# A change to a kernel

A Trainium2 kernel in Tile for eight cores. Each change is traced through the code before it is run; then its result is given, and at the end why.

## The inputs

From the reference program:

~~~python
kernel_name = 'mk_conv_preact_d2_conv_nchw256_cce28f'
~~~

The reference program's inputs, by name, type and shape, before any split over the cores:

~~~text
x: bfloat16 [4, 256, 128, 128]
L0_conv_w_conv: bfloat16 [9, 256]
L0_conv_gamma: bfloat16 [9]
L0_conv_beta: bfloat16 [9]
L1_conv_g_norm: bfloat16 [256]
L1_conv_b_norm: bfloat16 [256]
L1_conv_g_norm1: bfloat16 [64]
L1_conv_b_norm1: bfloat16 [64]
L1_conv_W_in: bfloat16 [256, 64]
L1_conv_W_conv: bfloat16 [128, 1, 4]
L1_conv_b_conv: bfloat16 [128]
L1_conv_W_xproj: bfloat16 [36, 128]
L1_conv_W_dt: bfloat16 [128, 4]
L1_conv_b_dt: bfloat16 [128]
L1_conv_A_log: bfloat16 [128, 16]
L1_conv_D_par: bfloat16 [128]
L1_conv_W_outp: bfloat16 [64, 128]
L1_conv_skip_scale: bfloat16 [1]
L1_conv_W_fc1: bfloat16 [256, 64]
L1_conv_b_fc1: bfloat16 [256]
L1_conv_W_fc2: bfloat16 [64, 256]
L1_conv_b_fc2: bfloat16 [64]
L1_conv_W_out: bfloat16 [256, 256]
L1_conv_bn_g: bfloat16 [256]
L1_conv_bn_b: bfloat16 [256]
L1_conv_bn_mean: bfloat16 [256]
L1_conv_bn_var: bfloat16 [256]
~~~

## The kernel

This version passes the check below. Parts that the changes do not touch are left out, as marked.

~~~python
from contextlib import ExitStack
import concourse.bass as bass
import concourse.tile as tile
from concourse import mybir
from concourse.masks import make_identity
F32 = mybir.dt.float32
BF16 = mybir.dt.bfloat16
ACT = mybir.ActivationFunctionType
ALU = mybir.AluOpType
AX = mybir.AxisListType
L = 16384
# ... lines 12 to 20 stand in the diff
        "x": (("core_a", "core_b"), "hbm", None, None),
        "L0_conv_w_conv": (None, "hbm"),
        "L1_conv_g_norm": h,
        "L1_conv_b_norm": h,
        "L1_conv_W_out": ("hbm", None),
        "L1_conv_bn_g": h,
        "L1_conv_bn_b": h,
        "L1_conv_bn_mean": h,
        "L1_conv_bn_var": h,
    }
def kernel(tc, ins, outs):
    nc = tc.nc
    with ExitStack() as es:
        Body(tc, nc, ins, outs[0], es).run()
class Body:
    def __init__(self, tc, nc, ins, out, es):
        self.tc, self.nc, self.ins, self.out, self.es = tc, nc, ins, out, es
    def col(self, ap, n, name, dt=F32):
        nc = self.nc
        raw = self.wk.tile([n, 1], BF16, name=name + "_r")
        nc.sync.dma_start(out=raw[:], in_=ap.unsqueeze(1))
        t = self.cp.tile([n, 1], dt, name=name)
        nc.vector.tensor_copy(t[:], raw[:])
        return t
    def transpose(self, src, m, n, dst):
        nc = self.nc
        ps = self.ps.tile([128, 128], BF16, name="tps", tag="tps")
        nc.tensor.transpose(ps[:n, :m], src, self.ident[:m, :m])
        nc.vector.tensor_copy(dst, ps[:n, :m])
    def rstd(self, out, var):
        nc = self.nc
        nc.vector.tensor_scalar(out, var, 0.0, EPS, ALU.max, ALU.add)
        nc.scalar.activation(out, out, ACT.Sqrt)
        nc.vector.reciprocal(out, out)
    def run(self):
        tc, nc, es = self.tc, self.nc, self.es
        self.cp = es.enter_context(tc.tile_pool(name="const", bufs=1))
        self.dr = es.enter_context(tc.tile_pool(name="dr", bufs=1, space=bass.MemoryType.DRAM))
        self.pid = nc.sync.partition_id()
        self.pid_v = nc.vector.partition_id()
        with ExitStack() as s2:
            self.wk = s2.enter_context(tc.tile_pool(name="wk", bufs=1))
            self.ps = s2.enter_context(
                tc.tile_pool(name="ps", bufs=2, space=bass.MemoryType.PSUM)
            )
            self.load_x()
            self.masks()
            self.layer0()
            self.weights()
            self.gn2_ln()
        self.main()
    def load_x(self):
        nc = self.nc
        self.x = self.wk.tile([128, 128, 128], BF16, name="xraw")
        for i in range(8):
            nc.sync.dma_start(
                out=self.x[:, 16 * i : 16 * i + 16, :],
                in_=self.ins["x"][0, :, 16 * i : 16 * i + 16, :],
            )
    def masks(self):
        nc, cp, wk = self.nc, self.cp, self.wk
        idf = wk.tile([128, 128], F32, name="idf")
        make_identity(nc, idf[:])
        self.ident = cp.tile([128, 128], BF16, name="ident")
        nc.vector.tensor_copy(self.ident[:], idf[:])
        gm = wk.tile([128, 16], F32, name="gm")
        nc.vector.reduce_sum(gm[:], idf[:].rearrange("p (g d) -> p g d", g=16), axis=AX.X)
        self.g8 = wk.tile([128, 16, 8], F32, name="g8")
        nc.vector.tensor_scalar_mul(
            self.g8[:], gm[:].unsqueeze(2).to_broadcast([128, 16, 8]), 1.0 / 8.0
        )
        hm = wk.tile([128, 2], F32, name="hm")
        nc.vector.reduce_sum(hm[:], idf[:].rearrange("p (s d) -> p s d", s=2), axis=AX.X)
        self.b64 = cp.tile([128, 2, 64], BF16, name="b64")
        nc.vector.tensor_scalar_mul(
            self.b64[:], hm[:].unsqueeze(2).to_broadcast([128, 2, 64]), 1.0 / 64.0
        )
        self.one16 = cp.tile([16, 128], BF16, name="one16")
        nc.vector.memset(self.one16[:], 1.0)
        self.epsc = cp.tile([128, 1], F32, name="epsc")
# ... lines 101 to 103 left out
    def group_norm_coef(self, mean, ex2, name):
        nc, wk = self.nc, self.wk
        st = wk.tile([128, 2], F32, name=name + "_st")
        nc.vector.tensor_copy(st[:, 0:1], mean)
        nc.vector.tensor_copy(st[:, 1:2], ex2)
        ps = self.ps.tile([128, 2], F32, name=name + "_ps", tag="small")
        nc.tensor.matmul(
            ps[:], self.g8[:].rearrange("p a b -> p (a b)"), st[:], start=True, stop=True
# ... lines 112 to 123 left out
    def layer0(self):
# ... lines 125 to 129 left out
        for hb in range(16):
            rows = x[:, 8 * hb : 8 * hb + 8, :]
            nc.vector.tensor_reduce(
                pool16[:, hb, :],
                rows.rearrange("p hi (wb wi) -> p wb hi wi", wi=8),
                axis=AX.XY,
                op=ALU.add,
            )
            nc.scalar.activation(
                junk[:],
                rows.rearrange("p a b -> p (a b)"),
# ... lines 141 to 153 left out
        nc.vector.tensor_scalar(
            xp[:], pool16[:].rearrange("p a b -> p (a b)"), r64[:], t[:], ALU.mult, ALU.add
# ... lines 156 to 165 left out
        every = wk.tile([128, 8, 18], F32, name="sg_every")
        with tc.collective(
            replica_groups=[list(range(8))], shared_outs=[every[:]], sems=1
        ) as cc:
            inc = cc.remote_dma_broadcast_einops(
                every[:],
# ... lines 172 to 175 left out
            cc.wait_inc(cc.sems[0], inc, acquire=[every[:]])
# ... lines 177 to 181 left out
        for i in range(8):
            nc.scalar.activation(
# ... lines 184 to 186 left out
                bias=t[:],
                scale=r[:],
            )
        ev = every[:].rearrange("p (b h) f -> p b h f", h=2)
# ... lines 191 to 194 left out
        sq = wk.tile([128, 8, 9], F32, name="sigsq")
        nc.vector.tensor_mul(sq[:], sig[:], sig[:])
        st = wk.tile([128, 2, 9], F32, name="sigst")
        nc.vector.reduce_sum(st[:, 0, :], sig[:].rearrange("p b o -> p o b"), axis=AX.X)
        nc.vector.reduce_sum(st[:, 1, :], sq[:].rearrange("p b o -> p o b"), axis=AX.X)
        ps = self.ps.tile([128, 18], F32, name="sigps", tag="small")
        nc.tensor.matmul(
            ps[:], self.ones[:], st[:].rearrange("p a b -> p (a b)"), start=True, stop=True
# ... lines 203 to 208 left out
        rs = wk.tile([128, 9], F32, name="sigrs")
        self.rstd(rs[:], var[:])
        gb = wk.tile([128, 2, 9], BF16, name="sggb")
        nc.scalar.dma_start(
            out=gb[:, 0, :], in_=self.ins["L0_conv_gamma"][:].partition_broadcast(128)
        )
        nc.scalar.dma_start(
            out=gb[:, 1, :], in_=self.ins["L0_conv_beta"][:].partition_broadcast(128)
        )
        nc.vector.tensor_mul(rs[:], rs[:], gb[:, 0, :])
        sg = wk.tile([128, 9], F32, name="sg")
        nc.vector.tensor_copy(sg[:], sig[:, bass.ds(self.pid_v, 1), :].squeeze(1))
        nc.vector.tensor_sub(sg[:], sg[:], mv[:, 0, :])
        nc.vector.tensor_mul(sg[:], sg[:], rs[:])
        nc.vector.tensor_add(sg[:], sg[:], gb[:, 1, :])
        dg = wk.tile([128, 9, 128], BF16, name="dg")
        for k in range(9):
            nc.vector.tensor_scalar_mul(dg[:, k, :], self.ident[:], sg[:, k : k + 1])
        self.x1 = self.wk.tile([128, 2, L // 2], BF16, name="x1")
        self.x1d = self.dr.tile([128, 2, L // 2], BF16, name="x1d")
        self.bn = wk.tile([128, 64, 6], F32, name="bn2")
        for j in range(32):
# ... lines 231 to 240 left out
            xo = self.x1[:, :, 256 * j : 256 * j + 256]
# ... lines 242 to 246 left out
            for par in range(2):
                nc.vector.bn_stats(self.bn[:, 2 * j + par, :], xo[:, par, :])
            if j % 4 == 3:
                sl = slice(1024 * (j // 4), 1024 * (j // 4) + 1024)
                nc.sync.dma_start(out=self.x1d[:, :, sl], in_=self.x1[:, :, sl])
    def weights(self):
        nc, cp, wk, ins = self.nc, self.cp, self.wk, self.ins
        g = lambda k: ins["L1_conv_" + k][tuple(slice(None) for _ in ins["L1_conv_" + k].shape)]
# ... lines 255 to 265 left out
        tmp = wk.tile([128, 4, 128], BF16, name="taptmp")
        for j in range(4):
            nc.vector.tensor_scalar_mul(
                tmp[:, j, :], w2[:, 0, :, :].rearrange("p a b -> p (a b)"), wcf[:, j : j + 1]
            )
            self.transpose(tmp[:, j, :], 128, 128, self.tap[:, j, :])
        self.wz = cp.tile([128, 128], BF16, name="wz")
        self.transpose(w2[:, 1, :, :].rearrange("p a b -> p (a b)"), 128, 128, self.wz[:])
        self.b_conv = self.col(g("b_conv"), 128, "b_conv")
        self.b_dt = self.col(g("b_dt"), 128, "b_dt")
# ... lines 276 to 279 left out
        self.wbc = cp.tile([128, 32], BF16, name="wbc")
        nc.vector.tensor_copy(self.wbc[:], wxT[:, 4:36])
# ... lines 282 to 285 left out
        ps = self.ps.tile([128, 128], F32, name="wps", tag="small")
        nc.tensor.matmul(ps[:], wx[0:4, :], wdT[:], start=True, stop=True)
        self.wdt = cp.tile([128, 128], BF16, name="wdt")
        nc.vector.tensor_copy(self.wdt[:], ps[:])
        al = wk.tile([128, 16], BF16, name="al")
        nc.scalar.dma_start(out=al[:], in_=g("A_log")[:, :])
        self.A = cp.tile([128, 16], F32, name="A")
        nc.scalar.activation(self.A[:], al[:], ACT.Exp)
        nc.vector.tensor_scalar_mul(self.A[:], self.A[:], -1.0)
        dp = self.col(g("D_par"), 128, "D_par")
        self.dD = cp.tile([128, 128], BF16, name="dD")
        nc.vector.tensor_scalar_mul(self.dD[:], self.ident[:], dp[:])
# ... lines 298 to 304 left out
        self.wop = cp.tile([128, 2, 128], BF16, name="wop")
        nc.vector.memset(self.wop[:], 0.0)
        for s in range(2):
            nc.vector.tensor_scalar(
                self.wop[:, s, 64 * s : 64 * s + 64], woT[:], mo[:], None, ALU.subtract
# ... lines 310 to 314 left out
        for dup in range(2):
            nc.scalar.dma_start(
                out=gb1[64 * dup : 64 * dup + 64, 0:1], in_=g("g_norm1")[:].unsqueeze(1)
            )
            nc.scalar.dma_start(
                out=gb1[64 * dup : 64 * dup + 64, 1:2], in_=g("b_norm1")[:].unsqueeze(1)
            )
            for hh in range(2):
                nc.scalar.dma_start(
                    out=f1[:, hh, dup, :], in_=g("W_fc1")[128 * hh : 128 * hh + 128, :]
# ... lines 325 to 328 left out
        for hh in range(2):
            self.transpose(
                f1[:, hh, :, :].rearrange("p a b -> p (a b)"), 128, 128, fc1r[:, hh, :]
            )
            nc.vector.tensor_scalar_mul(self.fc1[:, hh, :], fc1r[:, hh, :], g1[:])
            b = self.col(g("b_fc1")[128 * hh : 128 * hh + 128], 128, "b_fc1_%d" % hh)
            ps = self.ps.tile([128, 1], F32, name="wps", tag="small")
            nc.tensor.matmul(ps[:], fc1r[0:64, hh, :], gb1[0:64, 1:2], start=True, stop=True)
            nc.vector.tensor_add(b[:], b[:], ps[:])
            self.b_fc1.append(b)
# ... lines 339 to 342 left out
        for hh in range(2):
            for s in range(2):
                self.transpose(
                    f2[:, 128 * hh : 128 * hh + 128],
                    64,
                    128,
                    self.fc2[:, s, hh, 64 * s : 64 * s + 64],
                )
        skr = wk.tile([128, 1], BF16, name="skr")
        nc.scalar.dma_start(out=skr[:], in_=g("skip_scale")[:].partition_broadcast(128))
# ... lines 353 to 355 left out
        nc.vector.tensor_scalar_mul(self.dskip[:], self.ident[:], skf[:])
        w = wk.tile([128, 256], BF16, name="wout")
# ... lines 358 to 360 left out
        self.wout = cp.tile([128, 2, 128], BF16, name="woutT")
        for hh in range(2):
            self.transpose(
                wp[:, 2 * hh : 2 * hh + 2, :].rearrange("p a b -> p (a b)"),
                128,
                128,
                self.wout[:, hh, :],
            )
        b2 = wk.tile([128, 1], BF16, name="b2")
        for dup in range(2):
            nc.scalar.dma_start(out=b2[64 * dup : 64 * dup + 64, :], in_=g("b_fc2")[:].unsqueeze(1))
        ps = self.ps.tile([128, 1], F32, name="wps", tag="small")
        for hh in range(2):
            nc.tensor.matmul(ps[:], self.wout[:, hh, :], b2[:], start=hh == 0, stop=hh == 1)
        bg, bb = self.col(g("bn_g"), 128, "bn_g"), self.col(g("bn_b"), 128, "bn_b")
        bm, bv = self.col(g("bn_mean"), 128, "bn_mean"), self.col(g("bn_var"), 128, "bn_var")
        self.osc = cp.tile([128, 1], F32, name="osc")
        self.rstd(self.osc[:], bv[:])
        nc.vector.tensor_mul(self.osc[:], self.osc[:], bg[:])
        self.osh = cp.tile([128, 1], F32, name="osh")
        nc.vector.tensor_sub(self.osh[:], ps[:], bm[:])
        nc.vector.tensor_mul(self.osh[:], self.osh[:], self.osc[:])
        nc.vector.tensor_add(self.osh[:], self.osh[:], bb[:])
        self.lnR = cp.tile([5, 128], BF16, name="lnR")
        self.lnM = cp.tile([5, 128], BF16, name="lnM")
        nc.vector.memset(self.lnR[:], 0.0)
        nc.vector.memset(self.lnM[:], 0.0)
        for i in range(2):
            nc.scalar.dma_start(out=self.lnR[i : i + 1, :], in_=g("g_norm")[:].unsqueeze(0))
            nc.scalar.dma_start(out=self.lnM[2 + i : 3 + i, :], in_=g("g_norm")[:].unsqueeze(0))
        nc.scalar.dma_start(out=self.lnM[4:5, :], in_=g("b_norm")[:].unsqueeze(0))
    def gn2_ln(self):
        tc, nc, wk = self.tc, self.nc, self.wk
        mv = wk.tile([128, 2], F32, name="mv2")
        nc.vector.bn_aggr(mv[:], self.bn[:].rearrange("p a b -> p (a b)"))
        ex2 = wk.tile([128, 1], F32, name="ex22")
        nc.vector.tensor_mul(ex2[:], mv[:, 0:1], mv[:, 0:1])
        nc.vector.tensor_add(ex2[:], ex2[:], mv[:, 1:2])
        r, t = self.group_norm_coef(mv[:, 0:1], ex2[:], "gn2")
        self.gn2 = self.cp.tile([128, 2], F32, name="gn2rt")
        nc.vector.tensor_copy(self.gn2[:, 0:1], r[:])
        nc.vector.tensor_copy(self.gn2[:, 1:2], t[:])
        sel = wk.tile([128, 32, 32], BF16, name="selrow")
        nc.vector.memset(sel[:], 0.0)
        for j in range(32):
            nc.vector.memset(sel[:, j, j : j + 1], 1.0)
        stp = self.ps.tile([32, 2, 512], F32, name="stp", tag="stp", bufs=1)
        for j in range(32):
            par, k0 = j // 16, 512 * (j % 16)
            src = self.x1[:, par, k0 : k0 + 512]
            xg = wk.tile([128, 512], BF16, name="lnxg", bufs=3)
            dst = xg[:]
            nc.vector.tensor_scalar(dst, src, r[:], t[:], ALU.mult, ALU.add)
            sq = wk.tile([128, 512], BF16, name="lnsq", bufs=3)
            nc.scalar.activation(sq[:], src, ACT.Square, bias=t[:], scale=r[:])
            nc.tensor.matmul(stp[:, 0, :], sel[:, j, :], dst, start=j == 0, stop=j == 31)
            nc.tensor.matmul(stp[:, 1, :], sel[:, j, :], sq[:], start=j == 0, stop=j == 31)
        mine = wk.tile([32, 1024], F32, name="ln_mine")
        nc.vector.tensor_copy(mine[:], stp[:].rearrange("p a b -> p (a b)"))
        every = self.dr.tile([8, 32, 1024], F32, name="ln_every")
        with tc.collective(
            replica_groups=[list(range(8))], shared_outs=[every[:]], sems=1
        ) as cc:
            inc = cc.remote_dma_broadcast_einops(
                every[:], mine[:], remote_sem=cc.sems[0], repeat="R p f -> S R p f"
            )
            cc.wait_inc(cc.sems[0], inc, acquire=[every[:]])
        pair = wk.tile([32, 2, 1024], F32, name="ln_pair")
        self.pb = nc.sync.snap(self.pid // 2)
        nc.sync.dma_start(
            out=pair[:], in_=every[:].rearrange("(b h) p f -> b p h f", h=2)[bass.ds(self.pb, 1), :, :, :].squeeze(0)
        )
        tot = wk.tile([32, 2, 512], F32, name="ln_tot")
        nc.vector.tensor_add(tot[:].rearrange("p a b -> p (a b)"), pair[:, 0, :], pair[:, 1, :])
        nc.vector.tensor_scalar_mul(tot[:], tot[:], 1.0 / 256.0)
        var = wk.tile([32, 512], F32, name="ln_var")
        nc.vector.tensor_mul(var[:], tot[:, 0, :], tot[:, 0, :])
        nc.vector.tensor_sub(var[:], tot[:, 1, :], var[:])
        rr = wk.tile([32, 512], F32, name="ln_rr")
        self.rstd(rr[:], var[:])
        mr = wk.tile([32, 512], F32, name="ln_mr")
        nc.vector.tensor_mul(mr[:], tot[:, 0, :], rr[:])
        nc.vector.tensor_scalar_mul(mr[:], mr[:], -1.0)
        rows = wk.tile([32, 5, 512], BF16, name="ln_rows")
        for i, v in ((0, rr), (2, mr)):
            nc.vector.tensor_copy(rows[:, i, :], v[:])
            nc.vector.tensor_sub(rows[:, i + 1, :], v[:], rows[:, i, :])
        nc.vector.memset(rows[:, 4, :], 1.0)
        self.rows = self.dr.tile([5, 32, 512], BF16, name="rows_d")
        nc.sync.dma_start(out=self.rows[:].rearrange("i j f -> j i f"), in_=rows[:])
# ... lines 451 to 508 stand in the diff
            nc.vector.tensor_copy(xs[:, :, 0:2], self.xs_prev[:, :, K : K + 2])
        self.xs_prev = xs
        nc.vector.tensor_scalar(
            xs[:, :, 2:], xs[:, :, 2:], self.gn2[:, 0:1], self.gn2[:, 1:2], ALU.mult, ALU.add
        )
        for par in range(2):
# ... lines 515 to 535 stand in the diff
                    nc.tensor.matmul(
# ... lines 537 to 687 stand in the diff
                pp = slice(64 * s, 64 * s + 64)
                for hh in range(2):
                    ps = self.pm.tile([128, K], F32, name="pf1", tag="m")
                    nc.tensor.matmul(
                        ps[:], self.fc1[pp, hh, :], ymn[pp, par, :], start=True, stop=True
                    )
# ... lines 694 to 699 stand in the diff
            )
            for s in range(2):
                for hh in range(2):
                    nc.tensor.matmul(
                        ps[:], self.fc2[:, s, hh, :], hg[:, s, hh, :],
# ... lines 705 to 717 stand in the diff
        ) as cc:
            inc = cc.remote_dma_broadcast_einops(
# ... lines 720 to 745 stand in the diff
~~~

## The check

Each version is built for the chip and then run in the instruction-level simulator with its race detector on. The run must end, and the outputs must be finite and agree with the reference within bounds. A version can fail by a data race, a semaphore race, a deadlock, NaN or inf, wrong values, a read of memory that it has not written, or a refusal by the build. The simulator fills memory that was never written with NaN and refuses most reads of bytes that still belong to an earlier tile. Tile gives a tile its slot at its first write; tiles of one tag take their slots in the order in which the code first writes them, while other ready work may be reordered; a deadlock over slots is found when the kernel is built.

## Change 1, to the kernel above

~~~diff
--- before.py
+++ after.py
@@ -12,9 +12,10 @@
 T = 1024
 K = T // 2
 NCH = L // T
-GN = 4
+GN = 2
 NU = 16 // GN
 EPS = 1e-5
+LNEXP = "natural_log_exp_and_others"
 def input_shard_spec():
     h = ("hbm",)
     return {
@@ -451,58 +452,152 @@
     def main(self):
         tc, nc = self.tc, self.nc
         P = lambda name, bufs, **k: self.es.enter_context(tc.tile_pool(name=name, bufs=bufs, **k))
-        self.pre = P("pre", 3)
-        self.grp = P("grp", 2)
+        self.pre = P("pre", 2)
+        self.grp = P("grp", 4)
         self.hpool = P("hpool", 1)
         self.post = P("post", 1)
         self.drm = P("drm", 3, space=bass.MemoryType.DRAM)
         PS = bass.MemoryType.PSUM
-        self.pb_ = P("pbp", 3, space=PS)
-        self.pm = P("pm", 3, space=PS)
+        self.pb_ = P("pbp", 2, space=PS)
+        self.pm = P("pm", 2, space=PS)
         self.py = P("py", 1, space=PS)
         self.hprev = {}
         self.st = {}
         self.xs_prev = None
-        units = [(c, s, q) for c in range(NCH) for s in range(2) for q in range(NU)]
-        n = len(units)
         self.u = {}
-        pu = 2 * NU
-        with tc.manual_schedule(engines={mybir.EngineType.Activation}):
-            self.prestage(0)
+        self.units = [(c, q) for c in range(NCH) for q in range(NU)]
+        n = len(self.units)
+        with tc.manual_schedule():
+            self.load_chunk(0)
+            self.drain(self.ln_apply(0))
+            self.load_chunk(1)
+            self.drain(self.silu_block(0), self.inputs(0))
+            self.tasks = []
+            self.wait_exps = []
+            self.blocked = False
             for i in range(-3, n + 2):
-                if 0 <= i + 3 < n:
-                    self.load(units[i + 3])
-                if 0 <= i + 2 < n:
-                    self.exps(units[i + 2])
-                    self.bx(units[i + 2])
-                if 0 <= i + 1 < n:
-                    self.abx(units[i + 1])
-                if 0 <= i < n:
-                    self.scan(units[i])
-                if 0 <= i + 1 < n:
-                    self.ca(units[i + 1])
-                if 0 <= i < n:
-                    self.ho(units[i])
-                if 0 <= i - 1 < n:
-                    self.yacc(units[i - 1])
-                c, j = divmod(i, pu)
-                if j == 2 and c + 1 < NCH:
-                    self.prestage(c + 1)
-                if j == 6 and c >= 1:
-                    self.poststage(c - 1)
-                    if c > 1:
-                        self.final(c - 2)
-            self.poststage(NCH - 1)
-            self.final(NCH - 2)
-            self.final(NCH - 1)
-    def prestage(self, c):
+                self.step(i)
+            c = NCH - 1
+            self.drain(self.post_ln(c), self.gelu_block(c))
+            self.load_pair(c - 1)
+            self.load_pair(c)
+            self.drain(self.silu_block(None, c - 1), self.silu_block(None, c))
+            self.store_out(c - 1)
+            self.store_out(c)
+    def drain(self, *gens):
+        for g in gens:
+            for _ in g:
+                pass
+    def chunk_tasks(self, c):
+        more = c + 1 < NCH
+        t = {}
+        def add(slot, per, gen):
+            t.setdefault(slot, []).append((per, gen))
+        if c >= 2:
+            add(2, 1, self.call(lambda: self.load_pair(c - 2)))
+        if more:
+            add(1, 1, self.ln_apply(c + 1))
+        if c >= 1:
+            add(6, 1, self.post_ln(c - 1))
+        add(11, 3, self.act_block(self.silu_block(c + 1 if more else None, c - 2 if c >= 2 else None)))
+        if more:
+            add(17, 1, self.inputs(c + 1))
+        if c >= 1:
+            add(22, 3, self.act_block(self.gelu_block(c - 1)))
+        if more:
+            add(27, 1, self.call(lambda: self.load_chunk(c + 2) if c + 2 < NCH else None))
+        if c >= 2:
+            add(30, 1, self.call(lambda: self.store_out(c - 2)))
+        return t
+    def call(self, f):
+        f()
+        yield
+    def act_block(self, gen):
+        self.blocked = True
+        for _ in gen:
+            yield
+        self.nc.scalar.preload_act_table_set(LNEXP)
+        self.blocked = False
+        yield
+    def slot(self, i, k):
+        c, j = divmod(i, NU)
+        t = 4 * j + k
+        if 0 <= c < NCH:
+            if t == 0:
+                self.sched = self.chunk_tasks(c)
+            self.tasks += self.sched.pop(t, [])
+        live = []
+        for per, gen in self.tasks:
+            done = False
+            for _ in range(per):
+                if next(gen, self) is self:
+                    done = True
+                    break
+            if not done:
+                live.append((per, gen))
+        self.tasks = live
+        if not self.blocked:
+            for f in self.wait_exps:
+                f()
+            self.wait_exps = []
+    def step(self, i):
+        units = self.units
+        U = lambda k: units[i + k] if 0 <= i + k < len(units) else None
+        if U(3):
+            self.load(U(3), "B")
+        if U(2):
+            self.load(U(2), "C")
+        if U(-1):
+            self.hc(U(-1))
+        if U(2):
+            self.bx_pool(U(2))
+        if i == -3:
+            self.wait_exps += self.exps(units[0], "a") + self.exps(units[1], "a")
+            self.wait_exps += self.exps(units[0], "ap") + self.exps(units[1], "ap")
+            self.wait_exps += self.exps(units[2], "a")
+        ex = []
+        if i >= 0:
+            if U(2):
+                ex += self.exps(U(2), "ap")
+            if U(3):
+                ex += self.exps(U(3), "a")
+        for k in range(4):
+            if ex:
+                self.wait_exps.append(ex.pop(0))
+            if k < 3:
+                if U(0):
+                    self.bp(U(0), k + 1)
+            elif U(1):
+                self.bp(U(1), 0)
+            if U(0):
+                self.scan(U(0), k)
+            if k == 0 and U(1):
+                self.abx(U(1))
+            if k == 1 and U(2):
+                self.bx_dve(U(2))
+            if k == 2 and U(1):
+                self.ca(U(1))
+            if k == 3 and U(0):
+                self.ho(U(0))
+            if U(-1):
+                self.yacc(U(-1), k)
+            un = U(-2)
+            if un and un[1] == NU - 1 and k < 2:
+                self.yg(un[0], k)
+            self.slot(i, k)
+    def load_chunk(self, c):
         nc, pre = self.nc, self.pre
         k0 = c * K
-        rows = pre.tile([5, 2, K], BF16, name="rowsc", bufs=2)
+        rows = pre.tile([5, 2, K], BF16, name="rowsc", bufs=1)
         for par in range(2):
             nc.sync.dma_start(out=rows[:, par, :], in_=self.rows[:, 16 * par + c, :])
-        xs = pre.tile([128, 2, 2 + K], BF16, name="xs")
+        xs = pre.tile([128, 2, 2 + K], BF16, name="xs", bufs=3)
         nc.sync.dma_start(out=xs[:, :, 2:], in_=self.x1d[:, :, k0 : k0 + K])
+        self.st[c] = dict(xs=xs, rows=rows)
+    def ln_apply(self, c):
+        nc, pre = self.nc, self.pre
+        st = self.st[c]
+        xs, rows = st["xs"], st["rows"]
         if c == 0:
             nc.vector.memset(xs[:, :, 0:2], 0.0)
         else:
@@ -515,21 +610,29 @@
             v = xs[:, par, 2:]
             pr = self.pm.tile([128, K], F32, name="pr", tag="m")
             nc.tensor.matmul(pr[:], self.lnR[:], rows[:, par, :], start=True, stop=True)
-            tmp = pre.tile([128, K], F32, name="lntmp", bufs=2)
-            nc.vector.tensor_mul(tmp[:], pr[:], v)
             pmm = self.pm.tile([128, K], F32, name="pmm", tag="m")
             nc.tensor.matmul(pmm[:], self.lnM[:], rows[:, par, :], start=True, stop=True)
+            yield
+            tmp = pre.tile([128, K], F32, name="lntmp", bufs=1)
+            nc.vector.tensor_mul(tmp[:], pr[:], v)
             nc.vector.tensor_add(v, pmm[:], tmp[:])
-        st = self.st[c] = dict(xs=xs)
-        taps = (
-            ((1, 2), (0, 1), (1, 1), (0, 0)),
-            ((0, 1), (1, 1), (0, 0), (1, 0)),
-        )
-        for s in range(2):
-            pp = slice(64 * s, 64 * s + 64)
-            xc = pre.tile([128, 2, K], BF16, name="xc")
-            zs = pre.tile([128, 2, K], BF16, name="zs")
-            for par in range(2):
+    def silu_block(self, c, cf=None):
+        nc, pre, post = self.nc, self.pre, self.post
+        pieces = []
+        if c is not None:
+            st = self.st[c]
+            xs = st["xs"]
+            xc = st["xc"] = pre.tile([128, 2, 2, K], BF16, name="xc")
+            zs = st["zs"] = pre.tile([128, 2, 2, K], BF16, name="zs")
+            dt = st["dt"] = pre.tile([128, 3, 2, K], BF16, name="dt")
+            bc = st["bc"] = pre.tile([32, 2, 2, K], BF16, name="bc", bufs=1)
+            bd = st["bd"] = self.drm.tile([32, 2, 2, K], BF16, name="bd")
+            taps = (
+                ((1, 2), (0, 1), (1, 1), (0, 0)),
+                ((0, 1), (1, 1), (0, 0), (1, 0)),
+            )
+            def f_xc(s, par):
+                pp = slice(64 * s, 64 * s + 64)
                 ps = self.pm.tile([128, K], F32, name="pxc", tag="m")
                 for j in range(4):
                     sp, sh = taps[par][j]
@@ -537,151 +640,131 @@
                         ps[:], self.tap[pp, j, :], xs[pp, sp, 2 - sh : 2 - sh + K],
                         start=j == 0, stop=j == 3,
                     )
-                nc.scalar.activation(xc[:, par, :], ps[:], ACT.Silu, bias=self.b_conv[:])
+                nc.scalar.activation(xc[:, s, par, :], ps[:], ACT.Silu, bias=self.b_conv[:])
+            def f_z(s, par):
+                pp = slice(64 * s, 64 * s + 64)
                 ps = self.pm.tile([128, K], F32, name="pz", tag="m")
                 nc.tensor.matmul(ps[:], self.wz[pp, :], xs[pp, par, 2:], start=True, stop=True)
-                nc.scalar.activation(zs[:, par, :], ps[:], ACT.Silu)
-            st[s] = dict(xc=xc, zs=zs)
+                nc.scalar.activation(zs[:, s, par, :], ps[:], ACT.Silu)
+            def f_bc(s, par):
+                ps = self.pm.tile([32, K], F32, name="pbc", tag="m")
+                nc.tensor.matmul(ps[:], self.wbc[:], xc[:, s, par, :], start=True, stop=True)
+                nc.scalar.copy(bc[:, s, par, :], ps[:])
+                if s == 1 and par == 1:
+                    nc.sync.dma_start(out=bd[:], in_=bc[:])
+            def f_dt(s, par):
+                ps = self.pm.tile([128, K], F32, name="pdt", tag="m")
+                nc.tensor.matmul(ps[:], self.wdt[:], xc[:, s, par, :], start=True, stop=True)
+                nc.scalar.activation(dt[:, par, s, :], ps[:], ACT.Softplus, bias=self.b_dt[:])
+        if cf is not None:
+            sl = post.tile([128, 2, K], BF16, name="sl")
+            x1 = post.tile([128, 2, K], BF16, name="x1c")
+            nc.sync.dma_start(out=x1[:], in_=self.x1d[:, :, cf * K : cf * K + K])
+            pair = self.st[cf]["pair"]
+            def f_out(par):
+                ps = self.pm.tile([128, K], F32, name="pfin", tag="m")
+                for hh in range(2):
+                    nc.tensor.matmul(
+                        ps[:], self.wout[:, hh, :], pair[:, hh, par * K : par * K + K],
+                        start=hh == 0, stop=hh == 1,
+                    )
+                nc.scalar.activation(
+                    sl[:, par, :], ps[:], ACT.Silu, bias=self.osh[:], scale=self.osc[:]
+                )
+            pieces = [(f_out, (0,)), (f_out, (1,))]
+        if c is not None:
+            sp4 = [(s, par) for s in range(2) for par in range(2)]
+            for a in sp4:
+                pieces.append((f_xc, a))
+            for a in sp4:
+                pieces.append((f_z, a))
+            z = pieces[-4:]
+            pieces = pieces[:-4]
+            xcs, pieces = pieces[-4:], pieces[:-4]
+            for a, b in zip(xcs, z):
+                pieces += [a, b]
+            for a in sp4:
+                pieces.append((f_bc, a))
+            for a in sp4:
+                pieces.append((f_dt, a))
+        for f, a in pieces:
+            f(*a)
+            yield
+        if cf is not None:
+            o = post.tile([128, K, 2], BF16, name="o")
+            nc.vector.tensor_add(o[:].rearrange("p k t -> p t k"), sl[:], x1[:])
+            every = self.drm.tile([8, 128, T], BF16, name="o_every", bufs=2)
+            self.gather(every, o[:].rearrange("p a b -> p (a b)"))
+            self.st[cf]["o_every"] = every
+            if c is None:
+                return
+    def inputs(self, c):
+        nc, pre = self.nc, self.pre
+        st = self.st[c]
+        dt, xc, bc = st["dt"], st["xc"], st["bc"]
+        u = st["u"] = pre.tile([128, 2, 2, K], BF16, name="u")
+        ucb = st["ucb"] = pre.tile([128, 2, K], BF16, name="ucb", bufs=1)
+        nc.vector.tensor_add(dt[:, 2], dt[:, 0], dt[:, 1])
+        nc.vector.tensor_mul(
+            u[:], dt[:, 0:2, :, :].rearrange("p t s k -> p s t k"), xc[:]
+        )
+        yield
         for s in range(2):
-            d = st[s]
-            dt = pre.tile([128, 3, K], BF16, name="dt")
-            u = pre.tile([128, 2, K], BF16, name="u")
-            for par in range(2):
-                ps = self.pm.tile([128, K], F32, name="pdt", tag="m")
-                nc.tensor.matmul(ps[:], self.wdt[:], d["xc"][:, par, :], start=True, stop=True)
-                nc.scalar.activation(dt[:, par, :], ps[:], ACT.Softplus, bias=self.b_dt[:])
-            nc.vector.tensor_add(dt[:, 2, :], dt[:, 0, :], dt[:, 1, :])
-            nc.vector.tensor_mul(u[:], dt[:, 0:2, :], d["xc"][:])
-            bd = self.drm.tile([32, 2, K], BF16, name="bd")
-            bc = pre.tile([32, 2, K], BF16, name="bc", bufs=2)
+            ps = self.pm.tile([16, K], F32, name="pc0", tag="m")
+            nc.tensor.matmul(ps[:], self.wbc[:, 16:32], xc[:, s, 0, :], start=True, stop=True)
             cb = pre.tile([16, K], BF16, name="cb", bufs=1)
-            for par in range(2):
-                ps = self.pm.tile([32, K], F32, name="pbc", tag="m")
-                nc.tensor.matmul(
-                    ps[:], self.wbc[:], d["xc"][:, par, :], start=True, stop=True
-                )
-                nc.scalar.copy(bc[:, par, :], ps[:])
-            nc.sync.dma_start(out=bd[:], in_=bc[:])
-            ps = self.pm.tile([16, K], F32, name="pc0", tag="m")
-            nc.tensor.matmul(ps[:], self.wbc[:, 16:32], d["xc"][:, 0, :], start=True, stop=True)
-            nc.vector.tensor_mul(cb[:], bc[0:16, 0, :], ps[:])
+            nc.vector.tensor_mul(cb[:], bc[0:16, s, 0, :], ps[:])
+            yield
             ps = self.pm.tile([128, K], F32, name="pcb", tag="m")
             nc.tensor.matmul(ps[:], self.one16[:], cb[:], start=True, stop=True)
-            ucb = pre.tile([128, K], BF16, name="ucb")
-            nc.vector.tensor_mul(ucb[:], ps[:], u[:, 0, :])
-            d.update(dt=dt, u=u, bd=bd, ucb=ucb)
-    def load(self, un):
-        nc, grp = self.nc, self.grp
-        c, s, q = un
-        bd = self.st[c][s]["bd"]
-        w = self.u[un] = {}
-        for name, r0 in (("B", GN * q), ("C", 16 + GN * q)):
-            t = w[name] = grp.tile([128, GN, 2, K], BF16, name="rep" + name, bufs=4)
-            nc.sync.dma_start(
-                out=t[:].rearrange("p n t k -> p (n t k)"),
-                in_=bd[r0 : r0 + GN, :, :]
-                .rearrange("n t k -> (n t k)")
-                .partition_broadcast(128),
-            )
-    def exps(self, un):
-        nc, grp = self.nc, self.grp
-        c, s, q = un
-        dt = self.st[c][s]["dt"]
-        w = self.u[un]
-        w["a"] = grp.tile([128, GN, 2, K], BF16, name="aeo")
-        w["ap"] = grp.tile([128, GN, K], F32, name="ap")
-        for n in range(GN):
-            sc = self.A[:, GN * q + n : GN * q + n + 1]
-            nc.scalar.activation(w["a"][:, n, :, :], dt[:, 0:2, :], ACT.Exp, scale=sc)
-            nc.scalar.activation(w["ap"][:, n, :], dt[:, 2, :], ACT.Exp, scale=sc)
-    def rep(self, t, n=GN):
-        return t.unsqueeze(1).to_broadcast([128, n, K])
-    def bx(self, un):
-        nc = self.nc
-        c, s, q = un
-        u, B = self.st[c][s]["u"], self.u[un]["B"]
-        nc.gpsimd.tensor_mul(B[:, :, 0, :], B[:, :, 0, :], self.rep(u[:, 0, :]))
-        nc.vector.tensor_mul(B[:, 1:, 1, :], B[:, 1:, 1, :], self.rep(u[:, 1, :], GN - 1))
-        nc.gpsimd.tensor_mul(B[:, 0, 1, :], B[:, 0, 1, :], u[:, 1, :])
-    def abx(self, un):
-        w = self.u[un]
-        B = w["B"]
-        self.nc.vector.tensor_mul(B[:, :, 0, :], B[:, :, 0, :], w["a"][:, :, 1, :])
-    def scan(self, un):
-        nc, grp = self.nc, self.grp
-        c, s, q = un
-        w = self.u[un]
-        h = w["h"] = grp.tile([128, GN, 2 + K], BF16, name="h", bufs=3)
-        hp = self.hprev.get((s, q))
-        if hp is None:
-            nc.vector.memset(h[:, :, 1:2], 0.0)
-        else:
-            nc.vector.tensor_copy(h[:, :, 1:2], hp[:])
-        for n in range(GN):
-            bp = self.pb_.tile([128, K], F32, name="bp")
-            nc.tensor.matmul(bp[:], self.ident[:], w["B"][:, n, 1, :], start=True, stop=False)
-            nc.tensor.matmul(bp[:], self.ident[:], w["B"][:, n, 0, :], start=False, stop=True)
-            nc.vector.tensor_tensor_scan(
-                h[:, n, 2:], w["ap"][:, n, :], bp[:], h[:, n, 1:2], ALU.mult, ALU.add
-            )
-        if c + 1 < NCH:
-            hc = self.hpool.tile([128, GN, 1], BF16, name="hc%d%d" % (s, q))
-            nc.vector.tensor_copy(hc[:], h[:, :, K + 1 : K + 2])
-            self.hprev[s, q] = hc
-    def ca(self, un):
-        w = self.u[un]
-        C = w["C"]
-        self.nc.vector.tensor_mul(C[:, :, 0, :], C[:, :, 0, :], w["a"][:, :, 0, :])
-    def ho(self, un):
-        nc = self.nc
-        w = self.u[un]
-        C, h = w["C"], w["h"]
-        nc.gpsimd.tensor_mul(C[:, :, 0, :], C[:, :, 0, :], h[:, :, 1 : 1 + K])
-        nc.vector.tensor_mul(C[:, :, 1, :], C[:, :, 1, :], h[:, :, 2:])
-    def yacc(self, un):
-        nc = self.nc
-        c, s, q = un
-        d, C = self.st[c][s], self.u.pop(un)["C"]
-        if q == 0:
-            y = d["y"] = self.py.tile([128, 2, K], F32, name="y")
-            for par in range(2):
-                nc.tensor.matmul(
-                    y[:, par, :], self.dD[:], d["xc"][:, par, :], start=True, stop=False
-                )
-            nc.tensor.matmul(y[:, 0, :], self.ident[:], d["ucb"][:], start=False, stop=False)
-        y = d["y"]
-        for n in range(GN):
-            last = q == NU - 1 and n == GN - 1
-            for par in range(2):
-                nc.tensor.matmul(
-                    y[:, par, :], self.ident[:], C[:, n, par, :], start=False, stop=last
-                )
-        if q == NU - 1:
-            yg = d["yg"] = self.pre.tile([128, 2, K], BF16, name="yg", bufs=4)
-            nc.vector.tensor_mul(yg[:], y[:], d["zs"][:])
-    def poststage(self, c):
-        tc, nc, post = self.tc, self.nc, self.post
+            yield
+            nc.vector.tensor_mul(ucb[:, s, :], ps[:], u[:, s, 0, :])
+    def post_ln(self, c):
+        nc, post = self.nc, self.post
         st = self.st[c]
-        ymn = post.tile([128, 2, K], BF16, name="ymn")
-        for par in range(2):
+        yg = st["yg"]
+        ymn = st["ymn"] = post.tile([128, 2, K], BF16, name="ymn")
+        w = {}
+        def a(par):
             ps = self.pm.tile([128, K], F32, name="pym", tag="m")
             for s in range(2):
                 nc.tensor.matmul(
-                    ps[:], self.wop[:, s, :], st[s]["yg"][:, par, :], start=s == 0, stop=s == 1
+                    ps[:], self.wop[:, s, :], yg[:, s, par, :], start=s == 0, stop=s == 1
                 )
             yc = post.tile([128, K], BF16, name="yc", bufs=2)
             nc.scalar.copy(yc[:], ps[:])
-            sq = post.tile([128, K], BF16, name="ysq", bufs=2)
+            sq = post.tile([128, K], BF16, name="ysq")
             nc.scalar.activation(sq[:], ps[:], ACT.Square)
+            w[par] = [yc, sq]
+        def b(par):
             pv = self.pm.tile([128, K], F32, name="pv", tag="m")
             nc.tensor.matmul(
-                pv[:], self.b64[:].rearrange("p a b -> p (a b)"), sq[:], start=True, stop=True
-            )
-            rs = post.tile([128, K], F32, name="yrs", bufs=2)
+                pv[:], self.b64[:].rearrange("p a b -> p (a b)"), w[par][1][:],
+                start=True, stop=True,
+            )
+            rs = post.tile([128, K], F32, name="yrs")
             nc.scalar.activation(rs[:], pv[:], ACT.Ln, bias=self.epsc[:])
             nc.scalar.activation(rs[:], rs[:], ACT.Exp, scale=-0.5)
-            nc.vector.tensor_mul(ymn[:, par, :], yc[:], rs[:])
-        xi = post.tile([128, 2, K], BF16, name="xi", bufs=2)
+            w[par].append(rs)
+        def d(par):
+            nc.vector.tensor_mul(ymn[:, par, :], w[par][0][:], w[par][2][:])
+        a(0)
+        yield
+        yield
+        b(0)
+        yield
+        a(1)
+        d(0)
+        yield
+        yield
+        b(1)
+        yield
+        d(1)
+    def gelu_block(self, c):
+        nc, post = self.nc, self.post
+        st = self.st[c]
+        ymn = st["ymn"]
+        xi = post.tile([128, 2, K], BF16, name="xi")
         for par in range(2):
             hg = post.tile([128, 2, 2, K], BF16, name="hg")
             for s in range(2):
@@ -694,6 +777,7 @@
                     nc.scalar.activation(
                         hg[:, s, hh, :], ps[:], ACT.Gelu, bias=self.b_fc1[hh][:]
                     )
+                    yield
             ps = self.pm.tile([128, K], F32, name="pf2", tag="m")
             nc.tensor.matmul(
                 ps[:], self.dskip[:], st["xs"][:, par, 2:], start=True, stop=False
@@ -705,13 +789,23 @@
                         start=False, stop=s == 1 and hh == 1,
                     )
             nc.scalar.copy(xi[:, par, :], ps[:])
-        every = self.drm.tile([8, 128, T], BF16, name="xi_every", bufs=2)
+            yield
+        every = st["xi_every"] = self.drm.tile([8, 128, T], BF16, name="xi_every", bufs=2)
         self.gather(every, xi[:].rearrange("p a b -> p (a b)"))
-        pair = post.tile([128, 2, T], BF16, name="xi_pair", bufs=1)
-        nc.sync.dma_start(
-            out=pair[:], in_=every[:].rearrange("(b h) p f -> b p h f", h=2)[bass.ds(self.pb, 1), :, :, :].squeeze(0)
-        )
-        st["pair"] = pair
+    def load_pair(self, c):
+        st = self.st[c]
+        pair = st["pair"] = self.post.tile([128, 2, T], BF16, name="xi_pair")
+        self.nc.sync.dma_start(
+            out=pair[:],
+            in_=st["xi_every"][:]
+            .rearrange("(b h) p f -> b p h f", h=2)[bass.ds(self.pb, 1), :, :, :]
+            .squeeze(0),
+        )
+    def store_out(self, c):
+        dst = self.out.rearrange("b (h p) y x -> (b h) p (y x)", h=2)
+        self.nc.sync.dma_start(
+            out=dst[:, :, c * T : c * T + T], in_=self.st.pop(c)["o_every"][:]
+        )
     def gather(self, every, mine):
         with self.tc.collective(
             replica_groups=[list(range(8))], shared_outs=[every[:]], sems=1
@@ -720,26 +814,126 @@
                 every[:], mine, remote_sem=cc.sems[0], repeat="R p f -> S R p f"
             )
             cc.wait_inc(cc.sems[0], inc, acquire=[every[:]])
-    def final(self, c):
-        nc, post = self.nc, self.post
-        st = self.st.pop(c)
-        k0 = c * K
-        sl = post.tile([128, 2, K], BF16, name="sl")
-        for par in range(2):
-            ps = self.pm.tile([128, K], F32, name="pfin", tag="m")
-            for hh in range(2):
+    def load(self, un, name):
+        nc, grp = self.nc, self.grp
+        c, q = un
+        bd = self.st[c]["bd"]
+        w = self.u.setdefault(un, {})
+        r0 = GN * q + (16 if name == "C" else 0)
+        t = w[name] = grp.tile([128, GN, 2, 2, K], BF16, name="rep" + name)
+        nc.sync.dma_start(
+            out=t[:].rearrange("p n s t k -> p (n s t k)"),
+            in_=bd[r0 : r0 + GN].rearrange("n s t k -> (n s t k)").partition_broadcast(128),
+        )
+    def exps(self, un, which):
+        nc, grp = self.nc, self.grp
+        c, q = un
+        def one(n):
+            dt = self.st[c]["dt"]
+            w = self.u.setdefault(un, {})
+            if which not in w:
+                w[which] = (
+                    grp.tile([128, GN, 2, 2, K], BF16, name="aeo", bufs=3)
+                    if which == "a"
+                    else grp.tile([128, GN, 2, K], F32, name="ap", bufs=3)
+                )
+            src = dt[:, 0:2] if which == "a" else dt[:, 2]
+            sc = self.A[:, GN * q + n : GN * q + n + 1]
+            nc.scalar.activation(w[which][:, n], src, ACT.Exp, scale=sc); w["d",which,n]=1
+        return [lambda n=n: one(n) for n in range(GN)]
+    def rep(self, t):
+        return t.unsqueeze(1).to_broadcast([128, GN, 2, K])
+    def bx_pool(self, un):
+        nc = self.nc
+        u, B = self.st[un[0]]["u"], self.u[un]["B"]
+        nc.gpsimd.tensor_mul(B[:, :, :, 0, :], B[:, :, :, 0, :], self.rep(u[:, :, 0, :]))
+        nc.gpsimd.tensor_mul(B[:, 0, 0, 1, :], B[:, 0, 0, 1, :], u[:, 0, 1, :])
+    def bx_dve(self, un):
+        nc = self.nc
+        u, B = self.st[un[0]]["u"], self.u[un]["B"]
+        nc.vector.tensor_mul(
+            B[:, :, 1, 1, :], B[:, :, 1, 1, :],
+            u[:, 1, 1, :].unsqueeze(1).to_broadcast([128, GN, K]),
+        )
+        nc.vector.tensor_mul(B[:, 1, 0, 1, :], B[:, 1, 0, 1, :], u[:, 0, 1, :])
+    def abx(self, un):
+        w = self.u[un]
+        B = w["B"]
+        if not (("d","a",1) in w and ("d","a",0) in w and ("d","ap",0) in w and ("d","ap",1) in w): print("BAD",un,w.keys())
+        a = w["a"][:].rearrange("p n t s k -> p t n s k")
+        self.nc.vector.tensor_mul(B[:, :, :, 0, :], B[:, :, :, 0, :], a[:, 1])
+    def ca(self, un):
+        w = self.u[un]
+        C = w["C"]
+        a = w["a"][:].rearrange("p n t s k -> p t n s k")
+        self.nc.vector.tensor_mul(C[:, :, :, 0, :], C[:, :, :, 0, :], a[:, 0])
+    def bp(self, un, k):
+        nc = self.nc
+        n, s = divmod(k, 2)
+        w = self.u[un]
+        bp = self.pb_.tile([128, K], F32, name="bp")
+        nc.tensor.matmul(bp[:], self.ident[:], w["B"][:, n, s, 1, :], start=True, stop=False)
+        nc.tensor.matmul(bp[:], self.ident[:], w["B"][:, n, s, 0, :], start=False, stop=True)
+        w["bp", k] = bp
+    def scan(self, un, k):
+        nc, grp = self.nc, self.grp
+        c, q = un
+        n, s = divmod(k, 2)
+        w = self.u[un]
+        if k == 0:
+            h = w["h"] = grp.tile([128, GN, 2, 2 + K], BF16, name="h", bufs=2)
+            hp = self.hprev.get(q)
+            if hp is None:
+                nc.vector.memset(h[:, :, :, 1:2], 0.0)
+            else:
+                nc.vector.tensor_copy(h[:, :, :, 1:2], hp[:])
+        h = w["h"]
+        nc.vector.tensor_tensor_scan(
+            h[:, n, s, 2:], w["ap"][:, n, s, :], w["bp", k][:], h[:, n, s, 1:2],
+            ALU.mult, ALU.add,
+        )
+        if k == 3 and c + 1 < NCH:
+            hc = self.hpool.tile([128, GN, 2, 1], BF16, name="hc%d" % q)
+            nc.vector.tensor_copy(hc[:], h[:, :, :, K + 1 : K + 2])
+            self.hprev[q] = hc
+    def ho(self, un):
+        w = self.u[un]
+        C, h = w["C"], w["h"]
+        self.nc.vector.tensor_mul(C[:, :, :, 1, :], C[:, :, :, 1, :], h[:, :, :, 2:])
+    def hc(self, un):
+        w = self.u[un]
+        C, h = w["C"], w["h"]
+        self.nc.gpsimd.tensor_mul(C[:, :, :, 0, :], C[:, :, :, 0, :], h[:, :, :, 1 : 1 + K])
+    def yacc(self, un, k):
+        nc = self.nc
+        c, q = un
+        st, C = self.st[c], self.u[un]["C"]
+        odd = [(n, s, 1) for n in range(GN) for s in range(2)]
+        even = [(n, s, 0) for n in range(GN) for s in range(2)]
+        if q == 0:
+            todo = ([], [], odd, even)[k]
+        else:
+            todo = (odd[0:2], odd[2:4], even[0:2], even[2:4])[k]
+        if q == 0 and k == 2:
+            y = st["y"] = self.py.tile([128, 2, 2, K], F32, name="y")
+            for s in range(2):
+                for par in range(2):
+                    nc.tensor.matmul(
+                        y[:, s, par, :], self.dD[:], st["xc"][:, s, par, :],
+                        start=True, stop=False,
+                    )
                 nc.tensor.matmul(
-                    ps[:], self.wout[:, hh, :], st["pair"][:, hh, par * K : par * K + K],
-                    start=hh == 0, stop=hh == 1,
+                    y[:, s, 0, :], self.ident[:], st["ucb"][:, s, :], start=False, stop=False
                 )
-            nc.scalar.activation(
-                sl[:, par, :], ps[:], ACT.Silu, bias=self.osh[:], scale=self.osc[:]
-            )
-        o = post.tile([128, K, 2], BF16, name="o", bufs=2)
-        x1 = post.tile([128, 2, K], BF16, name="x1c")
-        nc.sync.dma_start(out=x1[:], in_=self.x1d[:, :, k0 : k0 + K])
-        nc.vector.tensor_add(o[:].rearrange("p k t -> p t k"), sl[:], x1[:])
-        every = self.drm.tile([8, 128, T], BF16, name="o_every", bufs=2)
-        self.gather(every, o[:].rearrange("p a b -> p (a b)"))
-        dst = self.out.rearrange("b (h p) y x -> (b h) p (y x)", h=2)
-        nc.sync.dma_start(out=dst[:, :, c * T : c * T + T], in_=every[:])
+        for n, s, par in todo:
+            nc.tensor.matmul(
+                st["y"][:, s, par, :], self.ident[:], C[:, n, s, par, :],
+                start=False, stop=q == NU - 1 and n == GN - 1,
+            )
+        if k == 3:
+            self.u.pop(un)
+    def yg(self, c, s):
+        st = self.st[c]
+        if s == 0:
+            st["yg"] = self.pre.tile([128, 2, 2, K], BF16, name="yg", bufs=1)
+        self.nc.vector.tensor_mul(st["yg"][:, s], st["y"][:, s], st["zs"][:, s])
~~~

### Trace

1. Hunks in order.
 - Constants: `GN = 2`, so NU = 8. `LNEXP` is new.
 - `main`: pools become pre 2, grp 4, pbp 2, pm 2, py 1. A unit is now (chunk, q) covering both s. `manual_schedule()` names no engine subset. New drivers are `chunk_tasks`, `act_block`, `slot` and `step`.
 - `prestage` splits into `load_chunk`, `ln_apply`, `silu_block` and `inputs`. Tiles xc, zs, dt, u and bc gain an s dimension.
 - `poststage` splits into `post_ln`, `gelu_block`, `load_pair` and `store_out`. `final` moves into `silu_block(…, cf)`.
 - Unit work: `load`, `exps` (a list of closures), `bx_pool`, `bx_dve`, `abx` (with a `print("BAD"…)`), `ca`, `bp`, `scan`, `ho`, `hc`, `yacc`, `yg`. Tags aeo and ap have bufs=3, h has 2, repB and repC have 4.

2. PSUM. `y` is [128,2,2,512] F32 = 8192 B = 4 banks. pbp takes 2 and pm takes 2, giving 8 of 8 banks. Each `y[:, s, par, :]` is one 2 KiB bank, so every `start=True` clears only its own bank. Closed by the shapes.

3. SBUF in bytes per partition.
 - pre: xs 6168, rowsc 2048, lntmp 2048, xc 8192, zs 8192, dt 12288, bc 4096, u 8192, ucb 2048, cb 1024, yg 4096. Sum 58392.
 - grp: repB 32768, repC 32768, aeo 24576, ap 24576, h 8224. Sum 122912.
 - post: ymn 2048, yc 2048, ysq 1024, yrs 2048, xi 2048, hg 4096, pair 4096, sl, x1c and o 2048 each. Sum 23552.
 - Total 204856. The printed or inferable const tiles come to about 6.4 KB of large and small tiles, plus perhaps 512 for `ones`, whose definition is left out; hpool about 256. That gives about 212.1 KB, against the about 208 KiB that the Trainium skill's SBUF page calls usable. The fit is narrow and not fully provable, but the sum does not show an overflow.

4. Start-up. At i = -3, `wait_exps` gets a(0), a(1), ap(0), ap(1), a(2). `slot(-3,0)` has c = -1, so no tasks are added; `blocked` is False, so all ten closures run there. Then `bx_pool(0)` and `bx_dve(0)` run at i = -2, `abx(0)` at i = -1, k=0, and `bp(0,0)` at i = -1, k=3. Every read of units 0 to 2 follows its write. No fault at the start.

5. Slot reuse over aeo (3 slots). a(3) is first written at step 0, k=2, over unit 0's slot; the last reader `ca(0)` is at step -1, k=2. a(5) at step 2 takes unit 2's slot, whose last reader `ca(2)` is at step 1. ap(3) at step 1 replaces ap(0), last read by `scan(0,3)` at step 0. B of unit i+3 replaces unit i-1, last read by `bp(i-1,3)` at step i-1, k=2. C of unit i+2 replaces unit i-2, read by `yacc` at step i-1. No cycle over slots appears.

6. Can the block on exps make a producer come after its consumer? The exps of step i are appended one per k: ap(i+2) at k=0 and 1, a(i+3) n=0 at k=2 and n=1 at k=3. They are issued only by `if not self.blocked:` at the end of `slot`. Chunk 0, step 2, t = 8+k:
 - k=2, t=10: `a` of unit 5, n=0 is appended and issued in `slot`; the tile is made and its half n=0 written.
 - k=3, t=11: `a` of unit 5, n=1 is appended. Then `slot(2,3)` adds `add(11, 3, self.act_block(...))` and advances it three times in the same call. The first advance runs `self.blocked = True`. So the flush is skipped and n=1 stays queued.

7. When does `blocked` go back? For c=0, `silu_block(1, None)` has 4 f_xc + 4 f_z + 4 f_bc + 4 f_dt = 16 pieces, each one yield, three per slot. t=11 gives 3, t=12 gives 6, t=13 gives 9, t=14 gives 12, t=15 gives 15. At t=16 the 16th piece runs, the next advance ends the inner generator, runs `preload_act_table_set(LNEXP)` and sets `self.blocked = False`. The queue is therefore flushed at the end of `slot(4,0)`, t=16.

8. Who reads unit 5 before that? In `step(4)`, k=0, `if k == 0 and U(1): self.abx(U(1))` is `abx(units[5])`, and it stands before `self.slot(i, k)` in the loop body. `abx` multiplies with `a[:, 1]`, over both n. At that point n=1 of that aeo tile has no write in the program. `w["a"]` exists, thanks to n=0, so there is no KeyError. Key `("d","a",1)` is absent, so the `BAD` line prints and goes on.

9. Could Tile repair the order? Dependencies follow the access history of traced instructions. The ACT write of n=1 is traced after the read, so it becomes a write after a read and is ordered behind `abx`. Nothing moves the producer ahead. The bytes of n=1 lie in the slot that unit 2's `aeo` tile held, so the read touches bytes that still belong to an earlier tile, which the simulator refuses. This is the failure.

10. Later chunks. With c=2 the list has 18 pieces; t=16 ends at 18, and release comes at t=17, again after `abx` of the sixth unit at t=16. The gelu block at t=22 has 10 yields and releases at t=25; the held a of the next chunk's first unit is needed by `abx` only at t=28, so that block is harmless.

11. Remaining places. `inputs(c+1)` enters at t=17, behind the finished block in the task list, so dt is written first. `y` for chunk 1 starts at i=9, k=2, after both `yg` reads at i=9, k=0 and 1. `yg` bufs=1 is rewritten at i=17 after `post_ln(0)`, slots 6 on of chunk 1. GpSimd operands B, C, u, h are all in SBUF. `load` of unit 8's B at i=5 follows the bd store at t=16. These hold.

12. Weighing. The unwritten half of unit 5's `aeo` is read on every schedule, in the first chunk, since it follows from trace order alone. The SBUF total is the only earlier threat, a refusal at build, and the sum fits by a small margin. The slot checks show no deadlock. Forecast: the simulator will refuse the read in `abx` of stale bytes from an earlier tile.

Verdict before the run: it reads memory that it has not written, or goes out of bounds (chance of passing: 6 in 100).

### Result

The version read memory that it had not written, or went out of bounds.

~~~text
concourse.bass_interp.WorkerFailure: Worker process crashed during simulation: 1 (exit code 1), 2 (exit code 1), 3 (exit code 1), 4 (exit code 1), 5 (exit code 1), 6 (exit code 1), 7 (exit code 1), 8 (exit code 1)
Worker 1 raised RuntimeError: Attempt to read data for sbuf tensor aeo_1484 (id: 221) accessed memory that's potentially conflicting with
- aeo_1320 (line 836, id: 198)
~~~

## Trying a fix

Steps 6 to 9 found this fault: `aeo_1484` is likely unit 5's tile, `aeo_1320` unit 2's earlier one in the same slot. The silu block must start after unit 5's second `a` closure is issued; slot 12 gives that and leaves later work's order intact.

~~~diff
--- before.py
+++ after.py
@@ -500,5 +500,5 @@
         if c >= 1:
             add(6, 1, self.post_ln(c - 1))
-        add(11, 3, self.act_block(self.silu_block(c + 1 if more else None, c - 2 if c >= 2 else None)))
+        add(12, 3, self.act_block(self.silu_block(c + 1 if more else None, c - 2 if c >= 2 else None)))
         if more:
             add(17, 1, self.inputs(c + 1))
~~~

At t=11 both `a` halves are now written before `abx` at t=16. Sixteen pieces release at t=17, eighteen at t=18; the held `a` of unit 6 and `ap` of unit 5 are needed only at t=20. The new tight place is `inputs` at t=17, which runs just after the eighteenth piece has written `dt`. `BAD` may still print for a late `ap`, without effect. A hidden race in later chunks remains the chief risk. Chance of passing: 82 in 100.

The patched version passed the check.

The run confirms the forecast; the patched version was not run on a chip. The patch cures the fault, since both `a` halves of unit 5 are now issued at t=10 and t=11. It gives up nothing of the change and only starts the silu block one slot later. `inputs` at 17 now leans on list order, since with 16 pieces as with 18 the last one runs in that same slot. The debugging `print("BAD",un,w.keys())` could go too.

## Why change 1 failed

The deciding rule comes from how Tile builds dependencies: it takes them from the accesses in the order traced, so a write traced later stays after the read. The simulator's ownership rule then refuses that read. Before change 1, `exps` wrote a whole unit in one call, a step ahead of `abx`, and no flag could hold half of it back.

On a chip (not run), `abx` would multiply by stale exponentials: harm, from the code.

The trace in hindsight. The forecast was right, and steps 6 to 9 decided it. The recounts hold for t=11, 16 pieces, release at t=16, and the SBUF sum of 204856 bytes.

Two steps are false in a detail. Step 1 counts `store_out` among the parts of `poststage`; the store to the output stood in `final`, and nothing later rests on this. Step 11 says "the bd store at t=16"; the store rides on `f_bc(1, 1)`, the 12th piece in chunk 0, so in the failing version it is issued at t=14 there. In the patched version it comes at t=15. The step's conclusion survives both, since unit 8's B loads at i=5 (t=20).

Step 3 leaned on left-out const tiles; the results settle that doubt, since the kernel built and ran.

To carry over. When issue of producers is deferred behind a flag, count the slots from raising to lowering it and check, for every item queued from the slot where it rises until the release, that its first reader is traced after the release.
